# Regrouping the FFN's routed tiles from (3, 3, 2) to (2, 4, 2), with the event schedule, combine order and output stores rearranged to match

A Trainium2 kernel in raw Bass, reviewed for correctness before it was run.

## The reference

~~~python
import numpy as np
import jax
import jax.numpy as jnp
def _softmax(x, axis=-1):
    return jax.nn.softmax(x, axis=axis)
def _gelu(x):
    return jax.nn.gelu(x, approximate=True)
def _silu(x):
    return jax.nn.silu(x)
def _sigmoid(x):
    return jax.nn.sigmoid(x)
def _layernorm(x, axis=-1, eps=1e-05):
    m = jnp.mean(x, axis=axis, keepdims=True)
    v = jnp.var(x, axis=axis, keepdims=True)
    return (x - m) / jnp.sqrt(v + eps)
def _scatter_add(tgt, idx, src, axis=0):
    return tgt.at[idx].add(src)
def _segment_sum(src, seg, n):
    return jax.ops.segment_sum(src, seg, n)
kernel_name = 'mk_macaron_d1_jaxref_r4_f7536b'
def setup_inputs(seed: int=0):
    np.random.seed(seed)
    _w = jnp.asarray
    def _L0_attn_setup():
        import jax, jax.numpy as jnp
        import numpy as np
        D_MODEL = 256
        D_STATE = 64
        D_HEAD = 64
        N_HEADS = 16
        D_INNER = D_HEAD * N_HEADS
        K = 4
        BATCH = 4
        SEQ = 1024
        LN_EPS = 1e-05
        def _ssd_scan(xh, Bm, Cm, A_param):
            A_disc = jnp.exp(-jnp.exp(A_param))
            def step(h, inp):
                x_t, B_t, C_t = inp
                h = h * A_disc + B_t[:, None, None, :] * x_t[..., None]
                y_t = jnp.einsum('bhdn,bn->bhd', h, C_t)
                return (h, y_t)
            b = xh.shape[0]
            h0 = jnp.zeros((b, N_HEADS, D_HEAD, D_STATE), xh.dtype)
            xs = (jnp.swapaxes(xh, 0, 1), jnp.swapaxes(Bm, 0, 1), jnp.swapaxes(Cm, 0, 1))
            _, ys = jax.lax.scan(step, h0, xs)
            return jnp.swapaxes(ys, 0, 1)
        key = jax.random.key(seed)
        k0, k1, k2, k3, k4 = jax.random.split(key, 5)
        x = jax.random.normal(k0, (BATCH, SEQ, D_MODEL), jnp.float32)
        in_proj_w = jax.random.normal(k1, (2 * D_INNER + 2 * D_STATE, D_MODEL), jnp.float32) / np.sqrt(D_MODEL).astype(np.float32)
        conv_w = jax.random.normal(k2, (D_INNER, 1, K), jnp.float32) * 0.5
        conv_b = jax.random.normal(k3, (D_INNER,), jnp.float32) * 0.1
        A_param = jnp.broadcast_to(-jnp.log(jnp.arange(1, D_STATE + 1, dtype=jnp.float32))[None, None, :], (N_HEADS, D_HEAD, D_STATE))
        ln_w = jnp.ones((D_INNER,), jnp.float32)
        ln_b = jnp.zeros((D_INNER,), jnp.float32)
        out_proj_w = jax.random.normal(k4, (D_MODEL, D_INNER), jnp.float32) / np.sqrt(D_INNER).astype(np.float32)
        return {'x': x, 'in_proj_w': in_proj_w, 'conv_w': conv_w, 'conv_b': conv_b, 'A_param': A_param, 'ln_w': ln_w, 'ln_b': ln_b, 'out_proj_w': out_proj_w}
    _L0_attn_in = _L0_attn_setup()
    def _L0_ffn_setup():
        import jax, jax.numpy as jnp
        import numpy as np
        B, S, H = (1, 512, 256)
        E, K = (16, 4)
        G, TG = (4, 2)
        I_MOE = 128
        N_SH = 2
        SCALE = 2.5
        def _mlp(x, gw, uw, dw):
            return jax.nn.silu(x @ gw.T) * (x @ uw.T) @ dw.T
        def _route(x2d, router_weight, e_bias):
            T = x2d.shape[0]
            scores = jax.nn.sigmoid(x2d @ router_weight.T)
            sc = scores + e_bias[None, :]
            group_scores = jnp.sum(jax.lax.top_k(sc.reshape(T, G, E // G), 2)[0], axis=-1)
            _, gidx = jax.lax.top_k(group_scores, TG)
            gmask = jnp.zeros((T, G), sc.dtype).at[jnp.arange(T)[:, None], gidx].set(1.0)
            smask = jnp.repeat(gmask, E // G, axis=1)
            masked = jnp.where(smask > 0, sc, 0.0)
            _, tidx = jax.lax.top_k(masked, K)
            tw = jnp.take_along_axis(scores, tidx, axis=1)
            tw = tw / (jnp.sum(tw, axis=-1, keepdims=True) + 1e-20)
            tw = tw * SCALE
            return (tidx, tw)
        def _moe_forward(hidden_states, router_weight, e_bias, gate_w, up_w, down_w, sh_gate_w, sh_up_w, sh_down_w):
            orig_shape = hidden_states.shape
            x = hidden_states.reshape(-1, H)
            T = x.shape[0]
            tidx, tw = _route(x, router_weight, e_bias)
            g = jnp.einsum('th,eih->tei', x, gate_w)
            u = jnp.einsum('th,eih->tei', x, up_w)
            h = jax.nn.silu(g) * u
            yo = jnp.einsum('tei,ehi->teh', h, down_w)
            combine = jnp.zeros((T, E), tw.dtype).at[jnp.arange(T)[:, None], tidx].add(tw)
            routed = jnp.einsum('te,teh->th', combine, yo)
            shared = _mlp(hidden_states.reshape(-1, H), sh_gate_w, sh_up_w, sh_down_w)
            return (routed + shared).reshape(orig_shape)
        key = jax.random.key(seed)
        ks = jax.random.split(key, 9)
        s = 0.02
        return {'hidden_states': jax.random.normal(ks[0], (B, S, H), jnp.float32), 'router_weight': jax.random.normal(ks[1], (E, H), jnp.float32) * s, 'e_bias': jnp.zeros((E,), jnp.float32), 'gate_w': jax.random.normal(ks[2], (E, I_MOE, H), jnp.float32) * s, 'up_w': jax.random.normal(ks[3], (E, I_MOE, H), jnp.float32) * s, 'down_w': jax.random.normal(ks[4], (E, H, I_MOE), jnp.float32) * s, 'sh_gate_w': jax.random.normal(ks[5], (N_SH * I_MOE, H), jnp.float32) * s, 'sh_up_w': jax.random.normal(ks[6], (N_SH * I_MOE, H), jnp.float32) * s, 'sh_down_w': jax.random.normal(ks[7], (H, N_SH * I_MOE), jnp.float32) * s}
    _L0_ffn_in = _L0_ffn_setup()
    _d = {'L0_attn_x': _L0_attn_in['x'], 'L0_attn_in_proj_w': _L0_attn_in['in_proj_w'], 'L0_attn_conv_w': _L0_attn_in['conv_w'], 'L0_attn_conv_b': _L0_attn_in['conv_b'], 'L0_attn_A_param': _L0_attn_in['A_param'], 'L0_attn_ln_w': _L0_attn_in['ln_w'], 'L0_attn_ln_b': _L0_attn_in['ln_b'], 'L0_attn_out_proj_w': _L0_attn_in['out_proj_w'], 'L0_ffn_router_weight': _L0_ffn_in['router_weight'], 'L0_ffn_e_bias': _L0_ffn_in['e_bias'], 'L0_ffn_gate_w': _L0_ffn_in['gate_w'], 'L0_ffn_up_w': _L0_ffn_in['up_w'], 'L0_ffn_down_w': _L0_ffn_in['down_w'], 'L0_ffn_sh_gate_w': _L0_ffn_in['sh_gate_w'], 'L0_ffn_sh_up_w': _L0_ffn_in['sh_up_w'], 'L0_ffn_sh_down_w': _L0_ffn_in['sh_down_w']}
    _x0 = _d['L0_attn_x']
    _d['L0_attn_x'] = jax.random.normal(jax.random.fold_in(jax.random.key(seed), 1), (4, 1024, 256), dtype=_x0.dtype)
    del _x0
    return _d
def reference(L0_attn_x, L0_attn_in_proj_w, L0_attn_conv_w, L0_attn_conv_b, L0_attn_A_param, L0_attn_ln_w, L0_attn_ln_b, L0_attn_out_proj_w, L0_ffn_router_weight, L0_ffn_e_bias, L0_ffn_gate_w, L0_ffn_up_w, L0_ffn_down_w, L0_ffn_sh_gate_w, L0_ffn_sh_up_w, L0_ffn_sh_down_w):
    def _L0_attn_ref(x, in_proj_w, conv_w, conv_b, A_param, ln_w, ln_b, out_proj_w):
        import jax, jax.numpy as jnp
        import numpy as np
        D_MODEL = 256
        D_STATE = 64
        D_HEAD = 64
        N_HEADS = 16
        D_INNER = D_HEAD * N_HEADS
        K = 4
        BATCH = 4
        SEQ = 1024
        LN_EPS = 1e-05
        def _ssd_scan(xh, Bm, Cm, A_param):
            A_disc = jnp.exp(-jnp.exp(A_param))
            def step(h, inp):
                x_t, B_t, C_t = inp
                h = h * A_disc + B_t[:, None, None, :] * x_t[..., None]
                y_t = jnp.einsum('bhdn,bn->bhd', h, C_t)
                return (h, y_t)
            b = xh.shape[0]
            h0 = jnp.zeros((b, N_HEADS, D_HEAD, D_STATE), xh.dtype)
            xs = (jnp.swapaxes(xh, 0, 1), jnp.swapaxes(Bm, 0, 1), jnp.swapaxes(Cm, 0, 1))
            _, ys = jax.lax.scan(step, h0, xs)
            return jnp.swapaxes(ys, 0, 1)
        b, L, _ = x.shape
        xBC = x @ in_proj_w.T
        xc = xBC[..., :D_INNER]
        z = xBC[..., D_INNER:2 * D_INNER]
        Bm = xBC[..., 2 * D_INNER:2 * D_INNER + D_STATE]
        Cm = xBC[..., 2 * D_INNER + D_STATE:]
        xt = jnp.swapaxes(xc, 1, 2)
        y = jax.lax.conv_general_dilated(xt, conv_w, window_strides=(1,), padding=[(K - 1, 0)], feature_group_count=D_INNER, dimension_numbers=('NCH', 'OIH', 'NCH'))
        xc = jnp.swapaxes(y + conv_b[None, :, None], 1, 2)
        xc = jax.nn.silu(xc)
        xh = xc.reshape(b, L, N_HEADS, D_HEAD)
        yssd = _ssd_scan(xh, Bm, Cm, A_param).reshape(b, L, D_INNER)
        yg = yssd * jax.nn.silu(z)
        mu = yg.mean(-1, keepdims=True)
        var = yg.var(-1, keepdims=True)
        yn = (yg - mu) / jnp.sqrt(var + LN_EPS) * ln_w + ln_b
        return yn @ out_proj_w.T
    def _L0_ffn_ref(hidden_states, router_weight, e_bias, gate_w, up_w, down_w, sh_gate_w, sh_up_w, sh_down_w):
        import jax, jax.numpy as jnp
        import numpy as np
        B, S, H = (1, 512, 256)
        E, K = (16, 4)
        G, TG = (4, 2)
        I_MOE = 128
        N_SH = 2
        SCALE = 2.5
        def _mlp(x, gw, uw, dw):
            return jax.nn.silu(x @ gw.T) * (x @ uw.T) @ dw.T
        def _route(x2d, router_weight, e_bias):
            T = x2d.shape[0]
            scores = jax.nn.sigmoid(x2d @ router_weight.T)
            sc = scores + e_bias[None, :]
            group_scores = jnp.sum(jax.lax.top_k(sc.reshape(T, G, E // G), 2)[0], axis=-1)
            _, gidx = jax.lax.top_k(group_scores, TG)
            gmask = jnp.zeros((T, G), sc.dtype).at[jnp.arange(T)[:, None], gidx].set(1.0)
            smask = jnp.repeat(gmask, E // G, axis=1)
            masked = jnp.where(smask > 0, sc, 0.0)
            _, tidx = jax.lax.top_k(masked, K)
            tw = jnp.take_along_axis(scores, tidx, axis=1)
            tw = tw / (jnp.sum(tw, axis=-1, keepdims=True) + 1e-20)
            tw = tw * SCALE
            return (tidx, tw)
        def _moe_forward(hidden_states, router_weight, e_bias, gate_w, up_w, down_w, sh_gate_w, sh_up_w, sh_down_w):
            orig_shape = hidden_states.shape
            x = hidden_states.reshape(-1, H)
            T = x.shape[0]
            tidx, tw = _route(x, router_weight, e_bias)
            g = jnp.einsum('th,eih->tei', x, gate_w)
            u = jnp.einsum('th,eih->tei', x, up_w)
            h = jax.nn.silu(g) * u
            yo = jnp.einsum('tei,ehi->teh', h, down_w)
            combine = jnp.zeros((T, E), tw.dtype).at[jnp.arange(T)[:, None], tidx].add(tw)
            routed = jnp.einsum('te,teh->th', combine, yo)
            shared = _mlp(hidden_states.reshape(-1, H), sh_gate_w, sh_up_w, sh_down_w)
            return (routed + shared).reshape(orig_shape)
        return _moe_forward(hidden_states, router_weight, e_bias, gate_w, up_w, down_w, sh_gate_w, sh_up_w, sh_down_w)
    x = L0_attn_x
    x = x + 0.5 * _L0_ffn_ref(_layernorm(x, axis=-1), L0_ffn_router_weight, L0_ffn_e_bias, L0_ffn_gate_w, L0_ffn_up_w, L0_ffn_down_w, L0_ffn_sh_gate_w, L0_ffn_sh_up_w, L0_ffn_sh_down_w)
    x = x + _L0_attn_ref(_layernorm(x, axis=-1), L0_attn_in_proj_w, L0_attn_conv_w, L0_attn_conv_b, L0_attn_A_param, L0_attn_ln_w, L0_attn_ln_b, L0_attn_out_proj_w)
    x = x + 0.5 * _L0_ffn_ref(_layernorm(x, axis=-1), L0_ffn_router_weight, L0_ffn_e_bias, L0_ffn_gate_w, L0_ffn_up_w, L0_ffn_down_w, L0_ffn_sh_gate_w, L0_ffn_sh_up_w, L0_ffn_sh_down_w)
    return x
_drawn_inputs = setup_inputs
def setup_inputs(seed=0):
    import zlib
    import numpy as np
    out = dict(_drawn_inputs(seed))
    spreads = {'L0_attn_ln_w': (1.0, 0.2), 'L0_attn_ln_b': (0.0, 0.1), 'L0_ffn_e_bias': (0.0, 0.52)}
    factors = {'L0_ffn_router_weight': 8.0,
     'L0_ffn_gate_w': 4.041,
     'L0_ffn_up_w': 4.003,
     'L0_ffn_down_w': 4.011,
     'L0_ffn_sh_gate_w': 3.55,
     'L0_ffn_sh_up_w': 3.536,
     'L0_ffn_sh_down_w': 3.525}
    for name, (base, spread) in spreads.items():
        noise = np.random.default_rng([zlib.crc32(name.encode()), seed]).standard_normal(out[name].shape)
        drawn = base * np.exp(spread * noise) if base else spread * noise
        out[name] = jnp.asarray(drawn.astype(out[name].dtype))
    for name, factor in factors.items():
        out[name] = (out[name] * factor).astype(out[name].dtype)
    return out
~~~

## The kernel before

This version passed the check below.

Parts that the change does not touch are left out, as marked.

~~~python
from contextlib import ExitStack
import concourse.bass as bass
from concourse import mybir
P = 128
D = 256
KT = D // P
TOK = 4096
TILE = 512
SUB = TILE // P
NT = TOK // TILE
E = 16
SH = 2
NU = SH + E
GROUPS = 4
EPG = E // GROUPS
NB = TOK // P
GT = (3, 3, 2)
NG = len(GT)
TILE0 = [sum(GT[0:g]) for g in range(NG)]
GB = [SUB * n for n in GT]
GMAX = max(GB)
NP = NB // 2
PAIR0 = [2 * t for t in TILE0]
RP = [(4 * n + E) // 4 * 2 for n in GB]
XG_OF = (0, 1, 0)
XQ = 4
YO = 4
GBUF = 4
PIECES_W = [(0, SH), (SH, SH + 6), (SH + 6, SH + 11), (SH + 11, NU)]
NORMALIZE_AT = {("route", 1): 2, ("route", 3): 3, ("both", 6): 4, ("both", 8): 5, ("shared", 0): 6, ("shared", 1): 7}
LATE = (10, 11)
PER = 6
WORDS = [(2 * n + PER - 1) // PER for n in RP]
LOGITS = ((0, 0), (1, 0), (0, 2 * P))
ROUND = 8388608.0
SENTINEL = -3.0e38
TAKEN = -2.0e38
LN_EPS = 1e-5
DI = 1024
CT = DI // P
NST = 64
HALF = P // 2
TAPS = 4
BATCH = 4
PAIRS = DI // 2
COL_Z, COL_BC, COL_CB = DI, 2 * DI, 2 * DI + P
NCOL = 2 * DI + 2 * P
MAX_RATE = 1.25
F32 = mybir.dt.float32
F32R = mybir.dt.float32r
U32 = mybir.dt.uint32
I32 = mybir.dt.int32
ALU = mybir.AluOpType
ACT = mybir.ActivationFunctionType
AX = mybir.AxisListType
def pairs_of_tiles(eng, body):
    for par in range(2):
        body(par, par)
    with eng.Fori(1, NT // 2 - 1) as i:
        for par in range(2):
            body(i * 2 + par, par)
    for par in range(2):
        body(NT - 2 + par, par)
def more(t, ahead):
    return not isinstance(t, int) or t + ahead < NT
def combine_at(g, b):
    return (13 if g == 0 else 4) + 8 * b // 5
def ffn_events():
    for r in range(0, 6):
        yield "route", r
    for r in range(6, 10):
        yield "both", r
    for r in range(10, 12):
        yield "route", r
    for r in range(0, 4):
        yield "shared", r
    for r in range(12, 16):
        yield "route", r
    for r in (4, 5):
        yield "shared", r
    for g in range(NG):
        for i in range(RP[g]):
            yield "routed", (g, i)
    for r in (12, 13, 14, 15) + LATE:
        yield "shared", r
UNITS_OF = {"route": 0, "both": SH, "shared": SH, "routed": 1}
EVENTS = list(ffn_events())
OUTPUTS = [(kind, n) for kind, n in EVENTS if kind != "route"]
def ffn_block(nc, ctx, whole, consts, label, src, dst, scratch, w, shared_sems, nth):
    ident, upper, ones_m = consts["ident"], consts["upper"], consts["ones"]
    def sb(name, shape, dt=F32):
        return ctx.enter_context(nc.sbuf_tensor(f"{label}_{name}", shape, dt))
    def psum(name, shape):
        return ctx.enter_context(nc.psum_tensor(f"{label}_{name}", shape, F32))
    def sem(name):
        if name not in shared_sems:
            shared_sems[name] = whole.enter_context(nc.semaphore(f"ffn_{name}"))
        return shared_sems[name]
    def sems(name, n):
        return [sem(f"{name}{i}") for i in range(n)]
    xT_ps = psum("xT_ps", [P, 2, TILE])
    gu_ps = psum("gu_ps", [P, 2, TILE])
    hT_ps = psum("hT_ps", [P, 2, TILE])
    y_ps = psum("y_ps", [P, 2, TILE])
    wgu = sb("wgu", [P, NU, KT, 2 * P])
    wd = sb("wd", [P, NU, D])
    wr = sb("wr", [P, KT, E])
    xn = sb("xn", [P, NB, D])
    xin = sb("xin", [P, NT, SUB, D])
    xq = sb("xq", [P, XQ, SUB, D])
    gbuf = sb("gbuf", [P, GBUF, 4, D])
# ... lines 112 to 120 left out
    bn = sb("bn", [P, SUB, 6])
    mv = sb("mv", [P, NT, SUB, 2])
    var = sb("var", [P, NT, SUB])
    rstd = sb("rstd", [P, NT, SUB])
    nbias = sb("nbias", [P, NT, SUB])
    score_of = [sb("score0", [P, GMAX * E]), sb("score1", [P, GMAX * E])]
    sc_of = sb("sc", [P, GMAX * E])
# ... lines 128 to 153 left out
    small_in = sem("small_in")
    w_in = sems("w_in", len(PIECES_W))
    init_done = sem("init_done")
    filled = sems("filled", 2)
    x_in = sems("x_in", NT)
    q_in = sems("q_in", XQ)
    var_ready = sem("var_ready")
# ... lines 161 to 177 left out
    silu_done = sem("silu_done")
    h_ready = sem("h_ready")
    hT_in_psum = sem("hT_in_psum")
    hT_done = sems("hT_done", 2)
    y_in_psum = sem("y_in_psum")
    part_out = sem("part_out")
    y_out = sem("y_out")
    yo_stored = sems("yo_stored", YO)
    gathered = sems("gathered", GBUF)
    combined = sem("combined")
    stored = sem("stored")
    chain = sem("chain")
    xg = [scratch["xg"][XG_OF[g]] for g in range(NG)]
    yg = scratch["yg"]
    src_v = src.rearrange("(t p s) d -> t p s d", p=P, s=SUB)
    dst_v = dst.rearrange("(t p s) d -> t p s d", p=P, s=SUB)
    xg_v = [a.rearrange("(q p s) d -> q p s d", p=P, s=SUB) for a in xg]
    yg_v = [a.rearrange("(q p s) d -> q p s d", p=P, s=SUB) for a in yg]
    at_event = {e: k for k, e in enumerate(EVENTS)}
    FINAL = [("shared", 14), ("shared", 15)] + [("shared", r) for r in LATE]
    ROUTES = [(k, n) for k, (kind, n) in enumerate(EVENTS) if kind in ("route", "both")]
    COUNT_AT = [("both", 6), ("shared", 2), ("routed", (0, 5))]
    PACK_AT = [("both", 8), ("shared", 4), ("routed", (0, 9))]
    fresh = nth == 0
    def group_of_pair(r):
        return max(g for g in range(NG) if PAIR0[g] <= r)
    def routed_before(g):
        return sum(RP[0:g])
    def quad_no(g, q):
        return routed_before(g) // 2 + q
    def outputs_before(kinds, yy):
        return sum(kind in kinds for kind, _ in OUTPUTS[0:yy])
    def unit_table():
        j = yy = 0
        table = []
        for k, (kind, n) in enumerate(EVENTS):
            for u in range(UNITS_OF[kind]):
                table.append((kind, n, u, yy))
                j += 1
            yy += kind != "route"
        return table
    UNITS = unit_table()
    def routed_units(j):
        return sum(kind == "routed" for kind, _, _, _ in UNITS[0:j])
    def done_at(j):
        if j < 2:
            return None
        kind, n, u, yy = UNITS[j - 2]
        return (kind, n, yy) if u == UNITS_OF[kind] - 1 else None
    block = ctx.enter_context(nc.Block())
    @block.sync
    def _(sp):
# ... lines 230 to 233 left out
        def fill(g):
            for q in range(RP[g] // 2):
                sp.dma_start(xg_v[g][q], blank).then_inc(filled[g], 16)
        def load_quad(g, q):
# ... lines 238 to 240 left out
            if load >= XQ:
                old = load - XQ
                og = max(i for i in range(NG) if quad_no(i, 0) <= old)
                sp.wait_ge(xT_in_psum, at_event["routed", (og, 2 * (old - quad_no(og, 0)) + 1)] + 1)
            sp.dma_start(xq[:, load % XQ], xg_v[g][q]).then_inc(q_in[load % XQ], 16)
        def store_y(g, i):
            n = routed_before(g) + i
            sp.wait_ge(y_out, n + 1)
            sp.dma_start(yg_v[g][i // 2][:, 2 * (i % 2):2 * (i % 2) + 2, :],
                         yo[:, n % YO, :].rearrange("p (s d) -> p s d", s=2)).then_inc(yo_stored[n % YO], 16)
        def store_tile(t):
            sp.wait_ge(combined, SUB * (t + 1))
            if 2 * t + 1 in LATE:
                sp.wait_ge(part_out, outputs_before(("both", "shared"), [m for _, m in OUTPUTS].index(2 * t + 1)) + 1)
            sp.dma_start(dst_v[t], xin[:, t]).then_inc(stored, 16)
        sp.dma_start(wr[:], w["router"]).then_inc(small_in, 16)
        sp.dma_start(bias[:], w["e_bias"].partition_broadcast(P)).then_inc(small_in, 16)
        for t in range(NT):
            sp.dma_start(xin[:, t], src_v[t]).then_inc(x_in[t], 16)
        load_weights(0)
        if fresh:
            sp.wait_ge(init_done, 2 + NG)
            fill(0)
        for piece in range(1, len(PIECES_W)):
            load_weights(piece)
        if fresh:
            fill(1)
        for q in range(XQ):
            load_quad(0, q)
        for g in range(2):
            for i in range(RP[g]):
                store_y(g, i)
                if i % 2 == 0:
                    if XQ + i // 2 < RP[g] // 2:
                        load_quad(g, XQ + i // 2)
                    else:
                        load_quad(g + 1, XQ + i // 2 - RP[g] // 2)
                if g == 1:
                    for t in range(TILE0[1]):
                        if i == min(combine_at(0, SUB * t + SUB - 1) + 3, RP[1] - 1):
                            store_tile(t)
        for i in range(RP[2]):
            store_y(2, i)
            if i % 2 == 0 and XQ + i // 2 < RP[2] // 2:
                load_quad(2, XQ + i // 2)
            for t in range(TILE0[1], TILE0[2]):
                if i == combine_at(1, SUB * (t - TILE0[1]) + SUB - 1) + 3:
                    store_tile(t)
        for t in range(TILE0[1], NT):
            if t >= TILE0[2] or combine_at(1, SUB * (t - TILE0[1]) + SUB - 1) + 3 >= RP[2]:
                store_tile(t)
        sp.wait_ge(stored, 16 * NT)
    @block.gpsimd
    def _(pool):
        G = nc.gpsimd
        pool.wait_ge(consts["ready"], consts["count"])
        G.memset(half_neg[:], -0.5).then_inc(init_done, 1)
        for g in range(NG):
            G.memset(seg[g][:], 1.0).then_inc(init_done, 1)
        pool.wait_ge(init_done, 1 + NG)
        if fresh:
            G.memset(blank, 0.0).then_inc(init_done, 1)
        for g in range(NG):
            G.memset(seg[g][:, :, 0:1], 0.0).then_inc(init_done, 1)
        pool.wait_ge(init_done, 1 + 2 * NG + fresh)
        def rstd_of(t):
            pool.wait_ge(var_ready, t + 1)
            G.tensor_tensor(rstd[:, t], var[:, t], half_neg[:], ALU.pow).then_inc(rstd_ready, 1)
        def scatter(g, b):
            for k in range(4):
                G.indirect_dma_start(xg[g], bass.IndirectOffsetOnAxis(ap=rows[g][:, b, k:k + 1], axis=0),
                                     xn[:, SUB * TILE0[g] + b, :], None, bounds_check=2 * RP[g] * P - 1,
                                     oob_is_err=False).then_inc(scattered[g], 16)
        def scatter_group(g):
            pool.wait_ge(rows_ready, g + 1)
            if fresh and g < 2:
                pool.wait_ge(filled[g], 16 * (RP[g] // 2))
            if XG_OF[g] != g:
                pool.wait_ge(xT_in_psum, at_event["routed", (XG_OF[g], RP[XG_OF[g]] - 1)] + 1)
            for b in range(GB[g]):
                scatter(g, b)
                if g == 0 and b in (1, 2):
                    rstd_of(5 + b)
        def gather_group(g):
            upto = routed_before(g + 1)
            for s in range(YO):
                pool.wait_ge(yo_stored[s], 16 * len(range(s, upto, YO)))
            for b in range(GB[g]):
                n = SUB * TILE0[g] + b
                if n >= GBUF:
                    pool.wait_ge(combined, n - GBUF + 1)
                for k in range(4):
                    G.indirect_dma_start(gbuf[:, n % GBUF, k, :], None, yg[g],
                                         bass.IndirectOffsetOnAxis(ap=rows[g][:, b, k:k + 1], axis=0),
                                         bounds_check=2 * RP[g] * P - 1,
                                         oob_is_err=False).then_inc(gathered[n % GBUF], 16)
        for t in range(6):
# ... lines 338 to 345 left out
    def _(act):
        A = nc.scalar
        def normalize(t):
            act.wait_ge(x_in[t], 16)
            act.wait_ge(nbias_ready, t + 1)
# ... lines 351 to 356 left out
        def squash(g):
            act.wait_ge(logits_in_psum, PAIR0[g] + 2 * GT[g])
            if g == 2:
                act.wait_ge(weights_ready, 1)
            bank, col = LOGITS[g]
            A.activation(score_of[g % 2][:, 0:GB[g] * E], hT_ps[:, bank, col:col + GB[g] * E],
                         ACT.Sigmoid).then_inc(score_ready, 1)
        def silu(j):
            act.wait_ge(gu_ready, j + 1)
            if UNITS[j][0] == "routed":
                A.activation(sg[:, j % 2, :].rearrange("p (s i) -> p s i", s=2),
                             gu_ps[:, j % 2].rearrange("p (s c) -> p s c", s=2)[:, :, 0:P], ACT.Silu).then_inc(silu_done, 1)
            else:
                A.activation(sg[:, j % 2, :], gu_ps[:, j % 2, 0:2 * P], ACT.Silu).then_inc(silu_done, 1)
        def take_y(g, i, yy):
            n = routed_before(g) + i
            act.wait_ge(y_in_psum, yy + 1)
            if n >= YO:
                act.wait_ge(yo_stored[n % YO], 16 * (n // YO))
            A.copy(yo[:, n % YO, :], y_ps[:, yy % 2]).then_inc(y_out, 1)
        normalize(0)
        take_xT(0)
        normalize(1)
        j = 0
        for k, (kind, n) in enumerate(EVENTS):
            if (kind, n) == ("route", 5):
                squash(0)
            if k + 1 < len(EVENTS):
                take_xT(k + 1)
            if (kind, n) == ("route", 11):
                squash(1)
            if (kind, n) == ("route", 15):
                squash(2)
            if (kind, n) in NORMALIZE_AT:
                normalize(NORMALIZE_AT[kind, n])
            for u in range(UNITS_OF[kind]):
                silu(j)
                if done_at(j) and done_at(j)[0] == "routed":
                    take_y(*done_at(j)[1], done_at(j)[2])
                j += 1
    @block.vector
    def _(dve):
        V = nc.vector
        links = [0]
        def link(ins):
            links[0] += 1
            ins.then_inc(chain, 1)
            dve.wait_ge(chain, links[0])
        def new_chain():
# ... lines 406 to 425 left out
        def route_group_sums(g):
# ... lines 427 to 432 left out
            link(V.tensor_tensor(pmax, v[:, :, :, 0:EPG:2], v[:, :, :, 1:EPG:2], ALU.max))
            link(V.tensor_tensor(pmin, v[:, :, :, 0:EPG:2], v[:, :, :, 1:EPG:2], ALU.min))
            link(V.tensor_tensor(top1, pmax[:, :, :, 0], pmax[:, :, :, 1], ALU.max))
            link(V.tensor_tensor(mid1, pmax[:, :, :, 0], pmax[:, :, :, 1], ALU.min))
            link(V.tensor_tensor(mid2, pmin[:, :, :, 0], pmin[:, :, :, 1], ALU.max))
            link(V.tensor_tensor(mid1, mid1, mid2, ALU.max))
# ... lines 439 to 502 left out
        def name_tiles(g):
# ... lines 504 to 507 left out
            link(V.tensor_reduce(e_of[:], tiles[:, 3], AX.X, ALU.add))
            V.tensor_scalar(e_of[:], e_of[:], float(E - 1), None, ALU.min).then_inc(e_ready, 1)
        def copy_words(g, k):
            dve.wait_ge(words_in_psum, g + 1)
# ... lines 512 to 529 left out
        def gate(j):
            dve.wait_ge(silu_done, j + 1)
            if UNITS[j][0] == "routed":
                V.tensor_tensor(h[:, j % 2, :].rearrange("p (s i) -> p s i", s=2),
                                gu_ps[:, j % 2].rearrange("p (s c) -> p s c", s=2)[:, :, P:2 * P],
                                sg[:, j % 2, :].rearrange("p (s i) -> p s i", s=2), ALU.mult).then_inc(h_ready, 1)
            else:
                V.tensor_tensor(hT[:, j % 4], gu_ps[:, j % 2, 2 * P:4 * P], sg[:, j % 2, :], ALU.mult).then_inc(hT_done[j % 2], 1)
        def take_hT(j):
            dve.wait_ge(hT_in_psum, routed_units(j) + 1)
            V.tensor_copy(hT[:, j % 4], hT_ps[:, j % 2, 0:2 * P]).then_inc(hT_done[j % 2], 1)
        def take_part(r, yy):
            dve.wait_ge(y_in_psum, yy + 1)
            if r in LATE:
                dve.wait_ge(combined, 2 * r + 2)
            part = xin[:, r // 2, 2 * (r % 2):2 * (r % 2) + 2, :].rearrange("p s d -> p (s d)")
            V.scalar_tensor_tensor(out=part, in0=y_ps[:, yy % 2], scalar=0.5, in1=part,
                                   op0=ALU.mult, op1=ALU.add).then_inc(part_out, 1)
        def combine(g, b):
            n = SUB * TILE0[g] + b
            r = n // 2
            new_chain()
            if r not in LATE:
                dve.wait_ge(part_out, outputs_before(("both", "shared"), [m for _, m in OUTPUTS].index(r)) + 1)
            dve.wait_ge(gathered[n % GBUF], 64 * (nth * NB // GBUF + n // GBUF + 1))
            for k in range(4):
# ... lines 556 to 560 left out
            ins.then_inc(combined, 1)
        def route_piece(g, i):
            if i == 0:
                route_group_sums(g)
# ... lines 565 to 577 left out
            if i == 9:
                order_weights(g, (2, 3))
        for g in range(GROUPS):
            V.memset(later[:, g:g + 1], float(GROUPS - 1 - g))
        link(V.memset(seek_of[:], SENTINEL))
        dve.wait_ge(init_done, 1 + 2 * NG + fresh)
        dve.wait_ge(small_in, 32)
        statistics(0)
        statistics(1)
        shift_of(0)
        shift_of(1)
        statistics(2)
        statistics(3)
        shift_of(2)
        shift_of(3)
        statistics(4)
        statistics(5)
        shift_of(4)
        shift_of(5)
        j = 0
        for k, (kind, n) in enumerate(EVENTS):
            if (kind, n) == ("route", 5):
                for i in range(3):
                    route_piece(0, i)
            for u in range(UNITS_OF[kind]):
                gate(j)
                if j >= 1 and UNITS[j - 1][0] == "routed":
                    take_hT(j - 1)
                if done_at(j) and done_at(j)[0] != "routed":
                    take_part(*done_at(j)[1:])
                j += 1
            for g in range(NG):
                if (kind, n) == COUNT_AT[g]:
                    copy_counts(g, k)
                if (kind, n) == PACK_AT[g]:
                    copy_words(g, k)
            if (kind, n) == ("both", 6):
                route_piece(0, 5)
                route_piece(0, 6)
                statistics(6)
            if (kind, n) == ("both", 7):
                statistics(7)
                route_piece(0, 7)
            if (kind, n) == ("both", 8):
                shift_of(6)
                route_piece(0, 8)
            if (kind, n) == ("both", 9):
                shift_of(7)
                route_piece(0, 9)
            if (kind, n) == ("route", 11):
                route_piece(1, 0)
            if (kind, n) == ("shared", 0):
                route_piece(1, 1)
            if (kind, n) == ("shared", 1):
                route_piece(1, 2)
            if (kind, n) == ("shared", 2):
                route_piece(1, 5)
            if (kind, n) == ("shared", 3):
                route_piece(1, 6)
            if (kind, n) == ("route", 13):
                route_piece(1, 7)
            if (kind, n) == ("route", 15):
                route_piece(1, 8)
            if (kind, n) == ("shared", 4):
                route_piece(1, 9)
            if kind == "routed" and n[0] == 0 and n[1] > 0:
                route_piece(2, n[1] - 1)
            if kind == "routed" and n[0] > 0:
                for b in range(GB[n[0] - 1]):
                    if combine_at(n[0] - 1, b) == n[1]:
                        combine(n[0] - 1, b)
            if (kind, n) in FINAL:
                combine(2, FINAL.index((kind, n)))
        take_part(LATE[-1], len(OUTPUTS) - 1)
        for b in range(4, GB[2]):
            combine(2, b)
    @block.tensor
    def _(pe):
        T = nc.tensor
        def turn_x(k):
            kind, n = EVENTS[k]
            if kind == "routed":
                load = quad_no(n[0], n[1] // 2)
                pe.wait_ge(q_in[load % XQ], 16 * (load // XQ + 1))
                of = [xq[:, load % XQ, 2 * (n[1] % 2) + s, :] for s in range(2)]
            else:
                pe.wait_ge(xn_ready, SUB * (n // 2 + 1))
                of = [xn[:, 2 * n + s, :] for s in range(2)]
            for g in range(NG):
                if k >= 2 and EVENTS[k - 2] == COUNT_AT[g]:
                    pe.wait_ge(counts_copied, g + 1)
                if k >= 2 and EVENTS[k - 2] == PACK_AT[g]:
                    pe.wait_ge(words_ready, g + 1)
            for s in range(2):
                for d in range(KT):
                    c = (2 * d + s) * P
                    last = T.transpose(xT_ps[:, k % 2, c:c + P], of[s][:, d * P:(d + 1) * P], ident[:])
# ... lines 675 to 694 left out
        def gate_up(j, k, experts):
            pe.wait_ge(xT_ready, k + 1)
            if j >= 2 and UNITS[j - 2][0] != "routed":
                pe.wait_ge(hT_done[j % 2], j // 2)
            if UNITS[j][0] == "routed":
                for s in range(2):
                    for d in range(KT):
                        last = T.matmul(gu_ps[:, j % 2, s * 2 * P:(s + 1) * 2 * P], x_of(k, s, d),
                                        weight(wgu[:, :, d, :], experts[s]), start=(d == 0), stop=(d == KT - 1))
            else:
                for half in range(2):
                    for d in range(KT):
# ... lines 707 to 717 left out
        def down(j, yy, experts):
            pe.wait_ge(hT_done[j % 2], j // 2 + 1)
            if UNITS[j][0] != "routed":
                pe.wait_ge(hT_done[(j - 1) % 2], (j - 1) // 2 + 1)
            if yy >= 2:
                if OUTPUTS[yy - 2][0] == "routed":
                    pe.wait_ge(y_out, outputs_before(("routed",), yy - 1))
                else:
                    pe.wait_ge(part_out, outputs_before(("both", "shared"), yy - 1))
            kind = UNITS[j][0]
            units = [j] if kind == "routed" else [j - 1, j]
            for s in range(2):
                for i in units:
                    last = T.matmul(y_ps[:, yy % 2, s * D:(s + 1) * D], hT[:, i % 4, s * P:(s + 1) * P],
                                    weight(wd, experts[i][s]), start=(i == units[0]), stop=(i == units[-1]))
            last.then_inc(y_in_psum, 1)
        def count(g, k):
            pe.wait_ge(mask_ready, g + 1)
            m, n = mask_of[:, 0:GB[g] * E], GB[g] * E
            T.matmul(xT_ps[:, k % 2, 0:n], upper[:], m, start=True, stop=True)
            T.matmul(xT_ps[:, k % 2, n:2 * n], ones_m[:], m, start=True, stop=True).then_inc(counts_in_psum, 1)
        def pack(g, k):
            pe.wait_ge(e_ready, g + 1)
            T.matmul(xT_ps[0:1, k % 2, 0:WORDS[g]], e_of[:], consts["nibble"][:, 0:WORDS[g]],
                     start=True, stop=True).then_inc(words_in_psum, 1)
        def load_word(g, q):
            return pe.value_load(words[g][0:1, q:q + 1], min_val=0, max_val=(1 << 4 * PER) - 1)
        pe.wait_ge(consts["ready"], consts["count"])
        pe.wait_ge(small_in, 32)
        turn_x(0)
        j = 0
        experts, word = {}, {}
        for k, (kind, n) in enumerate(EVENTS):
            if (kind, n) == ("route", 5):
                router(k, n)
            if k + 1 < len(EVENTS):
                turn_x(k + 1)
            if kind in ("route", "both") and n != 5:
                router(k, n)
            if kind == "routed" and n == (0, 0):
                for piece in range(1, len(PIECES_W)):
                    pe.wait_ge(w_in[piece], 32)
            for u in range(UNITS_OF[kind]):
                if j == 0:
                    pe.wait_ge(w_in[0], 32)
                if kind == "routed":
                    g, i = n
                    if i == 0:
                        pe.wait_ge(words_ready, g + 1)
                        word[g, 0] = load_word(g, 0)
                    ex = [(word[g, (2 * i + s) // PER] >> (4 * ((2 * i + s) % PER))) & 15 for s in range(2)]
                else:
                    ex = [u, u]
                gate_up(j, k, ex)
                experts[j] = ex
                if kind == "routed" and (2 * n[1] + 2) % PER == 0 and n[1] + 1 < RP[n[0]]:
                    word[n[0], (2 * n[1] + 2) // PER] = load_word(n[0], (2 * n[1] + 2) // PER)
                if done_at(j):
                    down(j - 2, done_at(j)[2], experts)
                if j >= 1 and UNITS[j - 1][0] == "routed":
                    turn_h(j - 1)
                j += 1
            for g in range(NG):
                if (kind, n) == COUNT_AT[g]:
                    count(g, k)
                if (kind, n) == PACK_AT[g]:
                    pack(g, k)
        down(j - 1, len(OUTPUTS) - 1, experts)
def attn_block(nc, ctx, whole, consts, label, src, dst, scratch, w, used):
    ident = consts["ident"]
    def sb(name, shape, dt=F32):
        return ctx.enter_context(nc.sbuf_tensor(f"{label}_{name}", shape, dt))
    def psum(name, shape):
        return ctx.enter_context(nc.psum_tensor(f"{label}_{name}", shape, F32))
    def sem(name):
        return whole.enter_context(nc.semaphore(f"{label}_{name}"))
# ... lines 794 to 839 left out
    S = sb("S", [P, DI])
# ... lines 841 to 866 left out
    def after(eng, name, count):
        if not isinstance(count, int) or count > 0:
            eng.wait_ge(s[name], count)
    def settle(eng):
# ... lines 871 to 873 left out
    HALF_COL = NCOL // 2
    PIECES = [(HALF_COL, NCOL), (0, HALF_COL)]
    SPLIT = [(0, 3 * P), (3 * P, HALF_COL)]
# ... lines 877 to 881 left out
    INIT_P = 19
    block = ctx.enter_context(nc.Block())
    @block.sync
    def _(sp):
        def load_x(t):
            if isinstance(t, int):
                if t:
                    sp.wait_ge(s["ln_read"], t)
                sp.dma_start(x_ln[:], src_v[:, t * SUB:(t + 1) * SUB, :]).then_inc(s["x_in"], 16)
            else:
                at = sp.snap(t * SUB)
                sp.wait_ge(s["ln_read"], t)
# ... lines 894 to 899 left out
        sp.dma_start(taps[:], w["conv_w"]).then_inc(s["small_in"], 16)
        for i, name in enumerate(("conv_b", "ln_w", "ln_b")):
            sp.dma_start(vecs[:, i, :], w[name]).then_inc(s["small_in"], 16)
        sp.dma_start(ga[:], w["A_pairs"]).then_inc(s["ga_in"], 16)
# ... lines 904 to 932 left out
        def tile(t, par):
            if more(t, 2):
                load_x(t + 2)
            for q in range(SUB):
                if isinstance(t, int):
                    chunks, kept, sent = SUB * t + q + 1, 16 * (t + 1), 16 * (SUB * t + q + 1)
                else:
                    chunks = sp.snap(SUB * t + q + 1)
                    kept, sent = sp.snap(16 * (t + 1)), sp.snap(16 * (SUB * t + q + 1))
# ... lines 942 to 957 left out
                if q == 0:
                    if not (isinstance(t, int) and t == 0):
                        store(t - 1)
                    load_res(t)
                if q == 1 and more(t, 1):
                    keep_bc(t + 1, 1 - par)
        pairs_of_tiles(sp, tile)
        store(NT - 1)
        sp.wait_ge(s["stored"], 16 * NT)
        sp.wait_ge(s["x_in"], 16 * NT)
    @block.gpsimd
    def _(pool):
# ... lines 970 to 977 left out
        G = nc.gpsimd
# ... lines 979 to 1013 left out
        def scale_bc(t, par, parts=range(4)):
            pool.wait_ge(s["bc_copied"], 2 * (t + 1))
            for i in parts:
                k, n = ((0, P), (1, P), (0, HALF), (1, HALF))[i]
                to = g[0:n, i, :] if i < 3 else c_twice[0:HALF, par, :]
                G.tensor_tensor(to.rearrange("p (q t) -> p q t", q=SUB),
                                bc[0:n, k, :].rearrange("p (q t) -> p q t", q=SUB),
# ... lines 1021 to 1024 left out
        def first_tap(t, par, j):
# ... lines 1026 to 1031 left out
            if par == 0:
                link(G.tensor_tensor(carry[:, j, :], end, zeros[:], ALU.add))
                link(G.memset(before, 0.0))
            else:
                link(G.tensor_tensor(before, carry[:, j, :], zeros[:], ALU.add))
                link(G.tensor_copy(carry[:, j, :], end))
# ... lines 1038 to 1092 left out
    def _(act):
        A = nc.scalar
# ... lines 1095 to 1101 left out
        A.activation(chunk_decay[:], rate[:], ACT.Exp, scale=float(P)).then_inc(s["init_a"], 1)
        for n, (a, b) in enumerate(PIECES):
            act.wait_ge(s[f"w_in{n}"], 16)
            A.copy(win_hi[:, :, a:b], win_raw[n]).then_inc(s["w_hi"], 1)
# ... lines 1106 to 1184 left out
        def tile(t, par):
            nx = 1 - par
            for q in range(SUB):
                c = SUB * t + q
                if not (isinstance(c, int) and c == 0):
                    round_ynT(c - 1)
                if more(t, 1):
# ... lines 1192 to 1213 left out
                if q < SUB - 1:
                    normalize_y(c)
                    if more(t, 1):
# ... lines 1217 to 1220 left out
                        if q == 2:
                            round_m(t + 1, nx)
                    else:
                        round_X(c + 1)
                        silu_z(c + 1)
                else:
                    if more(t, 2):
                        copy_xp(t + 2, par, 0)
# ... lines 1229 to 1233 left out
        pairs_of_tiles(act, tile)
        round_ynT(SUB * NT - 1)
    @block.vector
    def _(dve):
        V = nc.vector
# ... lines 1239 to 1246 left out
        def statistics(t):
# ... lines 1248 to 1253 left out
            V.tensor_scalar(var[:], mv[:, :, 1], LN_EPS, None, ALU.add).then_inc(s["var_ready"], 1)
        def normalize(t):
            dve.wait_ge(s["rstd_ready"], t + 1)
            after(dve, "xT_in_psum", t)
# ... lines 1258 to 1281 left out
        def convolve(t, par, j, since=1, to=TAPS - 1):
# ... lines 1283 to 1287 left out
            for k in range(since, to):
                ins = V.scalar_tensor_tensor(out=acc, in0=raw[:, j % 2, k:k + TILE], scalar=taps[:, j, k:k + 1], in1=acc,
                                             op0=ALU.mult, op1=ALU.add)
                if k < TAPS - 2:
                    link(ins)
                else:
                    ins.then_inc(s["conv_done"], 1)
        def rest_of_ynT(c):
# ... lines 1296 to 1302 left out
        statistics(0)
        normalize(0)
        a, b = PIECES[0]
        dve.wait_ge(s["w_hi"], 1)
# ... lines 1307 to 1323 left out
        statistics(1)
        normalize(1)
        for j in range(CT):
            if j == 2:
# ... lines 1328 to 1355 left out
        def tile(t, par):
            nx = 1 - par
            for q in range(SUB):
                c = SUB * t + q
                start = isinstance(c, int) and c == 0
                first = par == 0 and q == 0
                if not start:
                    rest_of_ynT(c - 1)
                with dve.If(general == 1):
# ... lines 1365 to 1387 left out
                with dve.Else():
# ... lines 1389 to 1391 left out
                    if first:
                        V.tensor_copy(S[:], u).then_inc(s["S_ready"], 1)
                    else:
                        V.scalar_tensor_tensor(out=S[:], in0=S[:], scalar=chunk_decay[:, 0:1], in1=u,
                                               op0=ALU.mult, op1=ALU.add).then_inc(s["S_ready"], 1)
# ... lines 1397 to 1400 left out
                if q < SUB - 1:
# ... lines 1402 to 1408 left out
                    if more(t, 1):
                        convolve(t + 1, nx, 2 * q + 1)
                    if q == 0 and not start:
                        add_out(t - 1, c - 1, SUB - 1)
                    if q == 2:
# ... lines 1414 to 1418 left out
                    if q == 2 and more(t, 2):
                        normalize(t + 2)
                    rest_of_X(c + 1)
                    if more(t, 1):
                        convolve(t + 1, nx, 2 * q + 2)
                else:
                    if more(t, 2):
                        rest_of_xT(t + 2, par)
# ... lines 1427 to 1437 left out
    def _(pe):
# ... lines 1439 to 1464 left out
        def decays(t, par):
            pe.wait_ge(s["raw_ready"], CT * t + (CT if isinstance(t, int) and t == 0 else 6))
            pe.wait_ge(s["g_lo_ready"], 3 * (t + 1))
            for q in range(SUB):
# ... lines 1469 to 1480 left out
        def transpose_yn(c):
            pe.wait_ge(s["z_ready"], min(c + 2, SUB * NT) if isinstance(c, int) else c + 2)
            pe.wait_ge(s["yn_ready"], c + 1)
            for j in range(CT):
                last = nc.tensor.transpose(zy_ps[:, j // SUB, (j % SUB) * P:(j % SUB + 1) * P], yn[:, j * P:(j + 1) * P], ident[:])
            last.then_inc(s["yn_in_psum"], 1)
        def project_out(c):
            pe.wait_ge(s["ynT_lo_ready"], c + 1)
            pe.wait_ge(s["S_ready"], min(c + 2, SUB * NT) if isinstance(c, int) else c + 2)
            for j in range(CT):
                for i in range(2):
# ... lines 1492 to 1628 left out
def program(nc, x, in_proj, out_proj, conv_w, conv_b, ln_w, ln_b, A, A_pairs, gate_up, down, router, e_bias, out):
    def scratch(name, shape):
        return nc.dram_tensor(name, shape, F32, kind="Internal").ap()
# ... lines 1632 to 1635 left out
    with ExitStack() as whole:
        def const(name, shape):
            return whole.enter_context(nc.sbuf_tensor(name, shape, F32))
        ident, upper, ones = const("ident", [P, P]), const("upper", [P, P]), const("ones", [P, P])
        row_no, nibble = const("row_no", [P, 1]), const("nibble", [P, max(WORDS)])
        ready = whole.enter_context(nc.semaphore("ident_ready"))
# ... lines 1642 to 1670 left out
def kernel(**inputs):
# ... lines 1672 to 1685 left out
    arrays = dict(
# ... lines 1687 to 1693 left out
        A=i[attn + "A_param"].reshape(DI, NST),
# ... lines 1695 to 1702 left out
    for name, a in arrays.items():
        data[f"in_{name}"] = np.ascontiguousarray(a)
        args.append(nc.dram_tensor(f"in_{name}", a.shape, mybir.dt.from_np(a.dtype), kind="ExternalInput").ap())
    args.append(nc.dram_tensor("out", (TOK, D), F32, kind="ExternalOutput").ap())
# ... lines 1707 to 1710 left out
~~~

## The change

The change makes the first routing group smaller, so that routed expert work for it can start sooner, and gives the middle group four tiles. Shared-expert work moves to keep the tensor engine busy while routing runs, and pairs 2 and 3 join the late pairs whose shared part is added after the combine. The combines left over from groups 1 and 2 are spread over the final shared events through `LAST`. Output stores follow a precomputed `EARLY` table and an `AT_END` list.

~~~diff
--- before.py
+++ after.py
@@ -13,9 +13,9 @@
 NU = SH + E
 GROUPS = 4
 EPG = E // GROUPS
 NB = TOK // P
-GT = (3, 3, 2)
+GT = (2, 4, 2)
 NG = len(GT)
 TILE0 = [sum(GT[0:g]) for g in range(NG)]
 GB = [SUB * n for n in GT]
 GMAX = max(GB)
@@ -26,10 +26,10 @@
 XQ = 4
 YO = 4
 GBUF = 4
 PIECES_W = [(0, SH), (SH, SH + 6), (SH + 6, SH + 11), (SH + 11, NU)]
-NORMALIZE_AT = {("route", 1): 2, ("route", 3): 3, ("both", 6): 4, ("both", 8): 5, ("shared", 0): 6, ("shared", 1): 7}
-LATE = (10, 11)
+NORMALIZE_AT = {("both", 4): 3, ("both", 6): 4, ("both", 7): 5, ("shared", 8): 6, ("shared", 9): 7}
+LATE = (2, 3, 10, 11)
 PER = 6
 WORDS = [(2 * n + PER - 1) // PER for n in RP]
 LOGITS = ((0, 0), (1, 0), (0, 2 * P))
 ROUND = 8388608.0
@@ -63,26 +63,24 @@
         body(NT - 2 + par, par)
 def more(t, ahead):
     return not isinstance(t, int) or t + ahead < NT
 def combine_at(g, b):
-    return (13 if g == 0 else 4) + 8 * b // 5
+    return (12 if g == 0 else 4) + 8 * b // 5
 def ffn_events():
-    for r in range(0, 6):
+    for r in range(0, 4):
         yield "route", r
-    for r in range(6, 10):
+    for r in range(4, 8):
         yield "both", r
-    for r in range(10, 12):
+    for r in range(8, 12):
         yield "route", r
-    for r in range(0, 4):
+    for r in (8, 9, 0, 1):
         yield "shared", r
     for r in range(12, 16):
         yield "route", r
-    for r in (4, 5):
-        yield "shared", r
     for g in range(NG):
         for i in range(RP[g]):
             yield "routed", (g, i)
-    for r in (12, 13, 14, 15) + LATE:
+    for r in (2, 3, 12, 13, 14, 15, 10, 11):
         yield "shared", r
 UNITS_OF = {"route": 0, "both": SH, "shared": SH, "routed": 1}
 EVENTS = list(ffn_events())
 OUTPUTS = [(kind, n) for kind, n in EVENTS if kind != "route"]
@@ -195,8 +193,17 @@
     yg_v = [a.rearrange("(q p s) d -> q p s d", p=P, s=SUB) for a in yg]
     at_event = {e: k for k, e in enumerate(EVENTS)}
     FINAL = [("shared", 14), ("shared", 15)] + [("shared", r) for r in LATE]
     ROUTES = [(k, n) for k, (kind, n) in enumerate(EVENTS) if kind in ("route", "both")]
+    COUNT_AT = [("both", 4), ("shared", 0), ("routed", (0, 5))]
+    PACK_AT = [("both", 6), ("routed", (0, 1)), ("routed", (0, 9))]
+    FINAL = [("shared", r) for r in (2, 3, 12, 13, 14, 15, 10, 11)]
+    LAST = [(1, 13), (1, 14), (1, 15)] + [(2, b) for b in range(GB[2])]
+    EARLY = [(g, combine_at(g, SUB * (t - TILE0[g]) + SUB - 1) + 3, t) for g in range(2)
+             for t in range(TILE0[g], TILE0[g + 1]) if 2 * t + 1 not in LATE]
+    EARLY = {(g + 1, i): t for g, i, t in EARLY if i < RP[g + 1]}
+    AT_END = [t for t in (4, 1, 6, 5, 7) if t not in EARLY.values()]
+    ROUTES = [(k, n) for k, (kind, n) in enumerate(EVENTS) if kind in ("route", "both")]
     COUNT_AT = [("both", 6), ("shared", 2), ("routed", (0, 5))]
     PACK_AT = [("both", 8), ("shared", 4), ("routed", (0, 9))]
     fresh = nth == 0
     def group_of_pair(r):
@@ -274,22 +281,18 @@
                     if XQ + i // 2 < RP[g] // 2:
                         load_quad(g, XQ + i // 2)
                     else:
                         load_quad(g + 1, XQ + i // 2 - RP[g] // 2)
-                if g == 1:
-                    for t in range(TILE0[1]):
-                        if i == min(combine_at(0, SUB * t + SUB - 1) + 3, RP[1] - 1):
-                            store_tile(t)
+                if (g, i) in EARLY:
+                    store_tile(EARLY[g, i])
         for i in range(RP[2]):
             store_y(2, i)
             if i % 2 == 0 and XQ + i // 2 < RP[2] // 2:
                 load_quad(2, XQ + i // 2)
-            for t in range(TILE0[1], TILE0[2]):
-                if i == combine_at(1, SUB * (t - TILE0[1]) + SUB - 1) + 3:
-                    store_tile(t)
-        for t in range(TILE0[1], NT):
-            if t >= TILE0[2] or combine_at(1, SUB * (t - TILE0[1]) + SUB - 1) + 3 >= RP[2]:
-                store_tile(t)
+            if (2, i) in EARLY:
+                store_tile(EARLY[2, i])
+        for t in AT_END:
+            store_tile(t)
         sp.wait_ge(stored, 16 * NT)
     @block.gpsimd
     def _(pool):
         G = nc.gpsimd
@@ -378,10 +381,11 @@
         take_xT(0)
         normalize(1)
         j = 0
         for k, (kind, n) in enumerate(EVENTS):
-            if (kind, n) == ("route", 5):
+            if (kind, n) == ("route", 3):
                 squash(0)
+                normalize(2)
             if k + 1 < len(EVENTS):
                 take_xT(k + 1)
             if (kind, n) == ("route", 11):
                 squash(1)
@@ -595,9 +599,9 @@
         shift_of(4)
         shift_of(5)
         j = 0
         for k, (kind, n) in enumerate(EVENTS):
-            if (kind, n) == ("route", 5):
+            if (kind, n) == ("route", 3):
                 for i in range(3):
                     route_piece(0, i)
             for u in range(UNITS_OF[kind]):
                 gate(j)
@@ -610,48 +614,48 @@
                 if (kind, n) == COUNT_AT[g]:
                     copy_counts(g, k)
                 if (kind, n) == PACK_AT[g]:
                     copy_words(g, k)
-            if (kind, n) == ("both", 6):
+            if (kind, n) == ("both", 4):
                 route_piece(0, 5)
                 route_piece(0, 6)
                 statistics(6)
-            if (kind, n) == ("both", 7):
+            if (kind, n) == ("both", 5):
                 statistics(7)
                 route_piece(0, 7)
-            if (kind, n) == ("both", 8):
+            if (kind, n) == ("both", 6):
                 shift_of(6)
                 route_piece(0, 8)
-            if (kind, n) == ("both", 9):
+            if (kind, n) == ("both", 7):
                 shift_of(7)
                 route_piece(0, 9)
             if (kind, n) == ("route", 11):
                 route_piece(1, 0)
+            if (kind, n) == ("shared", 8):
+                route_piece(1, 1)
+            if (kind, n) == ("shared", 9):
+                route_piece(1, 2)
             if (kind, n) == ("shared", 0):
-                route_piece(1, 1)
+                route_piece(1, 5)
             if (kind, n) == ("shared", 1):
-                route_piece(1, 2)
-            if (kind, n) == ("shared", 2):
-                route_piece(1, 5)
-            if (kind, n) == ("shared", 3):
                 route_piece(1, 6)
             if (kind, n) == ("route", 13):
                 route_piece(1, 7)
             if (kind, n) == ("route", 15):
                 route_piece(1, 8)
-            if (kind, n) == ("shared", 4):
+            if (kind, n) == ("routed", (0, 0)):
                 route_piece(1, 9)
             if kind == "routed" and n[0] == 0 and n[1] > 0:
                 route_piece(2, n[1] - 1)
             if kind == "routed" and n[0] > 0:
                 for b in range(GB[n[0] - 1]):
                     if combine_at(n[0] - 1, b) == n[1]:
                         combine(n[0] - 1, b)
             if (kind, n) in FINAL:
-                combine(2, FINAL.index((kind, n)))
-        take_part(LATE[-1], len(OUTPUTS) - 1)
-        for b in range(4, GB[2]):
-            combine(2, b)
+                combine(*LAST[FINAL.index((kind, n))])
+        take_part(FINAL[-1][1], len(OUTPUTS) - 1)
+        for g, b in LAST[len(FINAL):]:
+            combine(g, b)
     @block.tensor
     def _(pe):
         T = nc.tensor
         def turn_x(k):
@@ -747,13 +751,13 @@
         turn_x(0)
         j = 0
         experts, word = {}, {}
         for k, (kind, n) in enumerate(EVENTS):
-            if (kind, n) == ("route", 5):
+            if (kind, n) == ("route", 3):
                 router(k, n)
             if k + 1 < len(EVENTS):
                 turn_x(k + 1)
-            if kind in ("route", "both") and n != 5:
+            if kind in ("route", "both") and n != 3:
                 router(k, n)
             if kind == "routed" and n == (0, 0):
                 for piece in range(1, len(PIECES_W)):
                     pe.wait_ge(w_in[piece], 32)
~~~

## The check

The check is the build for the chip, then a run in the instruction-level simulator with its race detector on. The run must end, and the outputs must be finite and agree with the reference within bounds. The ways it can end:

A. it passes
B. a data race: two accesses to the same memory (SBUF, PSUM or DRAM) that nothing orders, a PSUM bank conflict among them
C. a semaphore race: a wait that different increments can meet, or an increment or clear that is not ordered with a wait and can change what the wait sees
D. deadlock or hang: instructions wait on each other for ever, whether the build finds the cycle, the simulator stops, or the run times out
E. NaN or inf turns up in an output or on the way
F. wrong values: finite, but they differ from the reference by more than the check allows
G. a read of memory that was never written or still holds another tile's data, or an access out of bounds
H. the build refuses the kernel: no space, an operand or instruction that the hardware rules do not allow, or a check of the builder such as low-precision accumulation
I. the chip stops the program with an error

## The review, before the run

**Least trusted place: the constants block in `ffn_block`.** The change inserts `COUNT_AT = [("both", 4), ("shared", 0), ("routed", (0, 5))]` and `PACK_AT = [("both", 6), ("routed", (0, 1)), ("routed", (0, 9))]`. The two old assignments still stand below them and win:
- `COUNT_AT = [("both", 6), ("shared", 2), ("routed", (0, 5))]`
- `PACK_AT = [("both", 8), ("shared", 4), ("routed", (0, 9))]`

**New event list.**
- k=0..3: route 0–3
- k=4..7: both 4–7
- k=8..11: route 8–11
- k=12..15: shared 8, 9, 0, 1
- k=16..19: route 12–15
- k=20..107: routed, 24+40+24 events
- k=108..115: shared 2, 3, 12, 13, 14, 15, 10, 11

`("both", 8)` and `("shared", 4)` no longer exist. `("shared", 2)` is now k=108, after all routed work.

**Consequence for `words_ready`.** `pack(g, k)` and `copy_words(g, k)` are emitted only where `(kind, n) == PACK_AT[g]`. For g=0 and g=1 that never matches, so neither engine emits them, and nothing fails in Python. At k=20 the PE reaches `pe.wait_ge(words_ready, g + 1)` with g=0. The only other candidate, group 2's pack, sits at `("routed", (0, 9))`, later in the same PE stream, so it cannot release the wait.

The other engines stop too:
- ACT in `silu(16)`, waiting for `gu_ready` 17.
- DVE likely in `route_piece(1, 7)` at k=17, on `words_ready`.
- SP in `store_y(0, 0)`, on `y_out` 1.
- Pool in `scatter_group(2)`, on `rows_ready` 3.

This is the unsatisfiable semaphore wait that the Trainium skill's "Debugging Trainium Hangs" page lists first among kernel-level causes.

**Consequence for counts, earlier in time.** DVE runs `route_piece(0, 5)` and `(0, 6)` at `("both", 4)`, but `copy_counts(0, k)` now runs at `("both", 6)`. In the old code piece 5 directly followed the copy, so it very likely consumes the counts. In the first block those bytes would be unwritten, hence NaN in the simulator. Row offsets for the scatter would then be garbage; the indirect DMAs have `bounds_check` with `oob_is_err=False`. If the simulator stops on a NaN or an unwritten read, that comes before the hang. The bodies of the pieces are not shown, so the tensors involved cannot be confirmed. `route_piece(1, 5)` likewise precedes group 1's count.

**Checked and found sound.**
- Sizes: `GB`=(8,16,8), `RP`=(24,40,24), `WORDS`=(8,14,8). `count` for g=1 uses 2·256=512 columns, exactly one bank. The largest group names 80 tiles, within 128 partitions.
- `LOGITS`: group 0 takes bank 0 columns 0–127, group 1 bank 1 columns 0–255, group 2 bank 0 columns 256–383. They are disjoint.
- `normalize(2)` follows `squash(0)` at route 3. PE issues `router(k, n)` for n=3 before `turn_x(4)`, so there is no cycle. Tiles 3–7 are normalised before their `turn_x`.
- `rstd_of(6)` and `rstd_of(7)` keep their order relative to pieces 7 and 8 and `shift_of`.
- `combine_at(1, b)` reaches 23 at b=12 and 24 at b=13. `LAST` therefore rightly begins at (1, 13), and its 11 entries cover 8 final events plus 3.
- `EARLY` is {(1,19):0, (2,11):2, (2,18):3} and `AT_END` is [4, 1, 6, 5, 7], so every tile is stored once.
- Late pairs wait `combined` ≥ 2r+2 before `take_part`, and tiles 1 and 5 wait on `part_out` before their store.
- SBUF growth from `GMAX` 12→16 is about 256 bytes per `[P, GMAX * E]` tensor. An overflow is unlikely, though some allocations are not shown.

The hang is certain if the run gets that far. The open question is whether the early counts read is reported first.

A 1%, B 4%, C 1%, D 55%, E 20%, G 13%, F 2%, H 3%, I 1%.

Forecast: D

## The result

The version read memory that it had not written, or went out of bounds.

~~~text
RuntimeError: Attempt to read data for sbuf tensor f1_counts (id: 49) accessed memory that's uninitialized
~~~

## The repair

A later version passed the same check. Against the failing version:

~~~diff
--- before.py
+++ after.py
@@ -186,31 +186,27 @@
     stored = sem("stored")
     chain = sem("chain")
     xg = [scratch["xg"][XG_OF[g]] for g in range(NG)]
     yg = scratch["yg"]
     src_v = src.rearrange("(t p s) d -> t p s d", p=P, s=SUB)
     dst_v = dst.rearrange("(t p s) d -> t p s d", p=P, s=SUB)
     xg_v = [a.rearrange("(q p s) d -> q p s d", p=P, s=SUB) for a in xg]
     yg_v = [a.rearrange("(q p s) d -> q p s d", p=P, s=SUB) for a in yg]
     at_event = {e: k for k, e in enumerate(EVENTS)}
-    FINAL = [("shared", 14), ("shared", 15)] + [("shared", r) for r in LATE]
-    ROUTES = [(k, n) for k, (kind, n) in enumerate(EVENTS) if kind in ("route", "both")]
-    COUNT_AT = [("both", 4), ("shared", 0), ("routed", (0, 5))]
-    PACK_AT = [("both", 6), ("routed", (0, 1)), ("routed", (0, 9))]
     FINAL = [("shared", r) for r in (2, 3, 12, 13, 14, 15, 10, 11)]
     LAST = [(1, 13), (1, 14), (1, 15)] + [(2, b) for b in range(GB[2])]
     EARLY = [(g, combine_at(g, SUB * (t - TILE0[g]) + SUB - 1) + 3, t) for g in range(2)
              for t in range(TILE0[g], TILE0[g + 1]) if 2 * t + 1 not in LATE]
     EARLY = {(g + 1, i): t for g, i, t in EARLY if i < RP[g + 1]}
     AT_END = [t for t in (4, 1, 6, 5, 7) if t not in EARLY.values()]
     ROUTES = [(k, n) for k, (kind, n) in enumerate(EVENTS) if kind in ("route", "both")]
-    COUNT_AT = [("both", 6), ("shared", 2), ("routed", (0, 5))]
-    PACK_AT = [("both", 8), ("shared", 4), ("routed", (0, 9))]
+    COUNT_AT = [("both", 4), ("shared", 0), ("routed", (0, 5))]
+    PACK_AT = [("both", 6), ("routed", (0, 1)), ("routed", (0, 9))]
     fresh = nth == 0
     def group_of_pair(r):
         return max(g for g in range(NG) if PAIR0[g] <= r)
     def routed_before(g):
         return sum(RP[0:g])
     def quad_no(g, q):
         return routed_before(g) // 2 + q
     def outputs_before(kinds, yy):
         return sum(kind in kinds for kind, _ in OUTPUTS[0:yy])
~~~

## Which parts matter

Each of these was run through the same check:

- only the part of the repair at lines 195 to 198 (from `FINAL = [("shared", 14), ("shared", 15)] + [("shared", r) for r in LAT`) of the failing version: read memory that it had not written, or went out of bounds, as before
- only the part of the repair at lines 206 to 207 (from `COUNT_AT = [("both", 6), ("shared", 2), ("routed", (0, 5))]`) of the failing version: passed the check

## Why

**The fault.** `ffn_block` assigns its schedule tables twice. The change inserts new tables with `COUNT_AT = [("both", 4), ("shared", 0), ("routed", (0, 5))]` and a matching `PACK_AT`. The old lines still stand below them:
- `COUNT_AT = [("both", 6), ("shared", 2), ("routed", (0, 5))]`
- `PACK_AT = [("both", 8), ("shared", 4), ("routed", (0, 9))]`

The later assignment wins, so the engine bodies that test `COUNT_AT` or `PACK_AT` read the old values. The event list and the `route_piece` calls already follow the new schedule.

**How the message comes about.** Under the new `ffn_events`, `("both", 4)` is k=4, `("both", 5)` is k=5 and `("both", 6)` is k=6. In the vector engine's loop, `copy_counts(g, k)` runs where `(kind, n) == COUNT_AT[g]`, so group 0's copy is placed at k=6. The calls `route_piece(0, 5)` and `route_piece(0, 6)` are placed at k=4, and `route_piece(0, 7)` at k=5.

All of these are in one engine's stream, so the three pieces run before the copy. Before the change, pieces 5 and 6 followed the copy within the same event. In the first FFN block nothing has filled the tensor yet, and the simulator reports `f1_counts` as uninitialized.

The bodies of `copy_counts` and of the pieces are left out. That the copy writes `counts`, and which instruction reads it first, are inferred from the names, the order and the message.

**Second effect of the same lines.** `("both", 8)` and `("shared", 4)` are no longer events. The test against `PACK_AT[g]` therefore never matches for groups 0 and 1, and neither `pack` nor `copy_words` is emitted for them.

On the tensor engine, `pe.wait_ge(words_ready, g + 1)` for group 0 stands at k=20, `("routed", (0, 0))`. The only pack that is emitted, group 2's, stands later in the same stream at `("routed", (0, 9))`. If `copy_words` is what raises `words_ready`, that wait could never be met. The run stopped at the counts read first, so this hang was not run.

**The repair.** The edit at lines 206 to 207 gives the effective tables their new values, and alone it passed the check. `copy_counts(0, k)` moves to `("both", 4)`. The `for g in range(NG)` test stands above the piece calls in the loop body, so the copy again precedes pieces 5 and 6. All three `PACK_AT` entries name events that exist. This cures the ordering: it puts the write before the read and emits the missing packs.

The deletion at lines 195 to 198 alone failed as before. Those four assignments (`FINAL`, `ROUTES`, `COUNT_AT`, `PACK_AT`) are each replaced further down before the engine bodies are built. Removing them is tidying.

**Not settled.** Lines 206 and 207 were not run apart. By reading, line 206 answers the message, and line 207 is needed for the packs to be emitted.

## On a chip

Yes, by the code: pieces 5 to 7 come before group 0's counts copy on the same engine, so any of them that reads `counts` would work on bytes that do not hold those counts, and any row numbers built from them would very likely be wrong. If the run went on, the tensor engine would probably stop for ever at `pe.wait_ge(words_ready, g + 1)`, since no pack for group 0 is emitted; the Trainium skill's "Debugging Trainium Hangs" names unsatisfiable semaphore waits as a cause of kernel hangs. Neither was run on a chip, and the bodies involved are left out.

## The review in hindsight

The review named the cause, the stale `COUNT_AT` and `PACK_AT` below the new ones, but chose D. It also found the early read: "In the first block those bytes would be unwritten". It even gave the rule for ordering the two effects: "If the simulator stops on a NaN or an unwritten read, that comes before the hang."

The step that went wrong was the weighting after that. By its own numbering the pieces stand at k=4, the copy at k=6 and the hang at k=20, so the likely read of `counts` precedes the hang by sixteen events. The old code, where pieces 5 and 6 directly followed the copy in the same event, supported that read. Yet D got 55%, against 33% for E and G together.

It also took "hence NaN in the simulator" as the likelier form of the early failure, giving E 20% and G 13%. Whether an unwritten read is reported directly or as a NaN is not something the kernel code shows. The piece bodies are left out, so some doubt about the reader was fair.

## What to carry to other kernels

When a schedule is rewritten as tables of events, look for a second assignment of the same name further down, because the last one made before the use is what the code reads. Check that every event named in a table still exists in the event list, since an equality test that never matches drops instructions without any Python error. When stale tables have several effects, number the events and check which failure the run can meet first; the numbers by themselves order only one engine's stream. Here an unwritten read at k=4 or k=5 on the vector engine did not depend on anything after the tensor engine's wait at k=20.
